# A change to a kernel

A Trainium2 kernel in raw Bass. Each change is traced through the code before it is run; then its result is given, and at the end why.

## The inputs

From the reference program:

~~~python
kernel_name = 'mk_cond_seq_d1_seqx_r2_8b4419'
_drawn_inputs = setup_inputs
def setup_inputs(seed: int=0):
    np.random.seed(seed)
    _w = jnp.asarray
    def _rec_inputs():
        import jax
        import jax.numpy as jnp
        _rk = jax.random.key(seed)
        x = -0.0003929 + 0.9999 * jax.random.normal(jax.random.fold_in(_rk, 1), (4, 1024, 512), jnp.float32)
        _lenS = 1024 - jax.random.randint(jax.random.fold_in(_rk, 7), (4,), 0, max(1, 1024 // 4) + 1, jnp.int32)
        _lenS2 = 1024 - jax.random.randint(jax.random.fold_in(_rk, 8), (4,), 0, max(1, 1024 // 4) + 1, jnp.int32)
        cond_256 = -0.0209273 + 1.04763 * jax.random.normal(jax.random.fold_in(_rk, 11), (4, 128), jnp.float32)
        return (x, cond_256)
    x, cond_256 = _rec_inputs()
    def _L0_cond_setup():
        import jax, jax.numpy as jnp
        import numpy as np
        EPS = 1e-06
        def act_quant(x):
            scale = 127.0 / jnp.clip(jnp.max(jnp.abs(x), axis=-1, keepdims=True), 1e-05, None)
            return jnp.clip(jnp.round(x * scale), -128.0, 127.0) / scale
        def weight_quant(w):
            scale = 1.0 / jnp.clip(jnp.mean(jnp.abs(w)), 1e-05, None)
            return jnp.clip(jnp.round(w * scale), -1.0, 1.0) / scale
        key = jax.random.key(seed)
        k0, k1, k2, k3, k4 = jax.random.split(key, 5)
        B, S, D, FF, C = (4, 2048, 512, 2048, 128)
        return {'x': jax.random.normal(k0, (B, S, D), jnp.float32), 'cond': jax.random.normal(k1, (B, C), jnp.float32), 'norm_w': jax.random.normal(k2, (D, C), jnp.float32) * 0.02, 'up_w': jax.random.normal(k3, (2 * FF, D), jnp.float32) * 0.02, 'down_w': jax.random.normal(k4, (D, FF), jnp.float32) * 0.02}
    _L0_cond_all = _L0_cond_setup()
    _L0_cond_in = {k: v for k, v in _L0_cond_all.items() if k in ('norm_w', 'up_w', 'down_w')}
    del _L0_cond_all
    return {'x': x, 'cond_256': cond_256, 'L0_cond_norm_w': _L0_cond_in['norm_w'], 'L0_cond_up_w': _L0_cond_in['up_w'], 'L0_cond_down_w': _L0_cond_in['down_w']}
def setup_inputs(seed=0):
    import zlib
    import numpy as np
    out = dict(_drawn_inputs(seed))
    spreads = {}
    factors = {}
    for name, (base, spread) in spreads.items():
        noise = np.random.default_rng([zlib.crc32(name.encode()), seed]).standard_normal(out[name].shape)
        drawn = base * np.exp(spread * noise) if base else spread * noise
        out[name] = jnp.asarray(drawn.astype(out[name].dtype))
    for name, factor in factors.items():
        out[name] = (out[name] * factor).astype(out[name].dtype)
    return out
~~~

## The kernel

This version passes the check below. Parts that the changes do not touch are left out, as marked.

~~~python
import math
from contextlib import ExitStack
import concourse.bass as bass
from concourse import mybir
P = 128
ALU = mybir.AluOpType
ACT = mybir.ActivationFunctionType
F32 = mybir.dt.float32
I32 = mybir.dt.int32
FP16 = mybir.dt.float16
BF16 = mybir.dt.bfloat16
AX = mybir.AxisListType
ROUND = 1.5 * 2.0 ** 23
EXPONENT = 0x7F800000
RSQRT_SEED = 0x5F3759DF
W_TOP = 2.0 ** 14
X_TOP = 2.0 ** 8
EPS = 1e-6
QMAX = 127.0
CLIP = 1e-5
OA21 = -1
OA22, OA11, OA12, OS3, OS1, OS2, OS4 = range(7)
XB11, XT1, XT2, XT3, XB21, XB22, XN4, XB12 = range(8)
NOP = 7
# ... lines 25 to 33 left out
):
    T, D = x_rows.shape
    NB, _, cols = x_cols.shape
    C, B = cond_t.shape
    J = up_t.shape[0]
    KT = D // P
    TB = T // NB
    HB = TB // 2
    TT = TB // P
    WJ = 2 * KT * P
    WO = NOP * 2 * P
    WA = 4 * 2 * P
    WS = 4 * 2 * P
    WL = WA + WS
    PAD = 2 * P
    XO = NOP * 2 * HB
    PER_B = NB // B
    DC = WJ // D
    ND = J // DC
    NJ = NB * J
    LS = 4
    RS = 3
    NV = 3
    NG = 2
    assert C == P and TB == 512 and D == 512 and cols == KT * TB and J == 16 and WJ == DC * D and NB == 8
    x_rows = x_rows.rearrange("(b p i) d -> b p (i d)", p=P, i=TT)
    out = out.rearrange("(b p i) d -> b p (i d)", p=P, i=TT)
    S_TILES = 10
    SUM_AT = (3, 5, 7, 9, 11, 13, 14, 15, 18, 20, 28, 30, 31, 33, 34, 35)
    SUM_EARLY = 8
    def in_seven(n):
        return n >= 2 * J or J <= n < J + S_TILES
    def sevens(n):
        return n - 2 * J + S_TILES if n >= 2 * J else min(max(n - J, 0), S_TILES)
    def made(c):
        if c == 0:
            return (XB11, XB12, XB21, XB22)
        if c == 1:
            return (XB11, XB12, XT1, XT2, XT3, XB21, XB22, XN4)
        return (XB11, XT1, XT2, XT3, XB21, XB22, XN4)
    def made_before(c):
        return sum(len(made(k)) for k in range(c))
    def made_at(c, k):
        return made_before(c) + made(c).index(k) + 1
    Q_ORDER = [*range(2, J), 0, 1]
    Q_AT = {j: k for k, j in enumerate(Q_ORDER)}
    Q_FIRST = 3
    Q_COUNT = (2, 1, 1) * 4
    def h_home(b, j):
        return J + j if j < 2 and b % 2 == 1 else j
    with ExitStack() as ctx:
        def sb(name, shape, dt):
            return ctx.enter_context(nc.sbuf_tensor(name, shape, dt))
        def sem(name):
            return ctx.enter_context(nc.semaphore(name))
        lo_dram = nc.dram_tensor("w_lo_dram", [J, P, WL], FP16, kind="Internal").ap()
# ... lines 90 to 92 left out
        dw = sb("dw", [P, J * D], BF16)
        sums = sb("sums", [P, 2 * WS], F32)
        xt = sb("xt", [P, KT, TB], F32)
        xs = sb("xs", [P, 2, D], F32)
        res = sb("res", [P, 2, D], F32)
# ... lines 98 to 106 left out
        raw = [q[:, k * 4 * TB:(k + 1) * 4 * TB].bitcast(F32) for k in range(RS)]
        junk = [q[:, 12 * TB + k * WJ:12 * TB + (k + 1) * WJ] for k in range(2)]
        down_sum_raw = [dw[:, k * 2 * WJ:(k + 1) * 2 * WJ].bitcast(F32) for k in range(4)]
        down_raw = [res[:, k, :] for k in range(2)]
        xs_first = h[:, 8 * TB:12 * TB]
        q_last = w_hi[:, 0:J * TB].bitcast(BF16)
        norm_sb = ta[:].rearrange("p a n -> p (a n)")
# ... lines 114 to 139 left out
        ps_v = ctx.enter_context(nc.psum_tensor("ps_v", [P, NV, TB], F32))
        ps_g = ctx.enter_context(nc.psum_tensor("ps_g", [P, NG, TB], F32))
        ps_y = ctx.enter_context(nc.psum_tensor("ps_y", [P, 2, TB], F32))
        ps_m = ctx.enter_context(nc.psum_tensor("ps_m", [P, TB], F32))
        consts_loaded = sem("consts_loaded")
        ident_ready = sem("ident_ready")
        up_loaded = [sem(f"up_loaded{k}") for k in range(RS)]
        sum_loaded = [sem("sum_loaded0"), sem("sum_loaded1")]
        down_sum_loaded = [sem(f"down_sum_loaded{k}") for k in range(4)]
        down_loaded = [sem("down_loaded0"), sem("down_loaded1")]
        xt_loaded = sem("xt_loaded")
        xs_first_loaded = sem("xs_first_loaded")
        xs_loaded = [sem("xs_loaded0"), sem("xs_loaded1")]
        res_loaded = [sem("res_loaded0"), sem("res_loaded1")]
# ... lines 154 to 174 left out
        ws_ready = sem("ws_ready")
# ... lines 176 to 181 left out
        d_pass = sem("d_pass")
        dw_ready = sem("dw_ready")
# ... lines 184 to 191 left out
        x_lo_ready = sem("x_lo_ready")
# ... lines 193 to 201 left out
        h_ready = sem("h_ready")
# ... lines 203 to 215 left out
        RS_STEPS = 11
        def spread_rs_at(c):
            return J // 2 + 1 if c == 1 else (c - 1) * J
        def rsqrt_at(c):
            return {1: 8, 2: 14, 3: J + 12}.get(c, (c - 2) * J + 11)
        def squares_at(c, i):
            return {1: 3, 2: 10, 3: J + 8}.get(c, (c - 2) * J + 6) + i
        def xs_tile(c, i):
            return (c - 1) * TT + i
        def y_tile(c, i):
            return c * TT + i
        def operand(k):
            return {
                XB11: xt[:, 0:2, 0:HB],
                XB12: xt[:, 0:2, HB:TB],
                XT1: ta[:],
                XT2: tb[:],
                XT3: xt[:, 0:2, HB:TB],
                XB21: xt[:, 2:4, 0:HB],
                XB22: xt[:, 2:4, HB:TB],
                XN4: ta[:],
            }[k]
        def x_at(c, k):
            if k == XB12:
                return (XT1 if c == 0 else XN4) * 2 * HB
            return ((c % 2) * NOP + k) * 2 * HB
        def wb(j):
            return PAD + j * WO
        def sum_tile(k):
            if k < SUM_EARLY:
                return w_lo[:, (k % LS) * WL + WA:(k % LS + 1) * WL]
            return xs[:, k % 2, :].bitcast(FP16)
        def sum_store(k):
            if k < SUM_EARLY:
                return sum_stored[k % LS], 16 * (k // LS + 1)
            return sum_stored[LS + k % 2], 16 * ((k - SUM_EARLY) // 2 + 1)
        block = ctx.enter_context(nc.Block())
        @block.sync
        def _(sp):
            def load_up(j):
                if j >= RS:
                    sp.wait_ge(w_ready, j - RS + 1)
                sp.dma_start(raw[j % RS], up_t[j]).then_inc(up_loaded[j % RS], 16)
            def store_lo(j):
                sp.wait_ge(w_ready, j + 1)
                sp.dma_start(lo_dram[j][:, 0:WA], w_lo[:, (j % LS) * WL:(j % LS) * WL + WA]).then_inc(lo_stored[j % LS], 16)
            def load_sum(k):
                if k >= 2:
                    sp.wait_ge(ws_ready, k - 1)
                sp.dma_start(sums[:, (k % 2) * WS:(k % 2 + 1) * WS], up_t[k]).then_inc(sum_loaded[k % 2], 16)
            def store_sum(k):
                stored, _ = sum_store(k)
                sp.wait_ge(ws_ready, k + 1)
                sp.dma_start(lo_dram[k][:, WA:WL], sum_tile(k)).then_inc(stored, 16)
            def load_lo(n):
# ... lines 271 to 283 left out
                    sp.dma_start(w_lo[:, at:at + WA], lo_dram[j][:, 0:WA]).then_inc(lo_loaded[n % LS], 16)
            def load_xt(c):
                if c >= 1:
                    sp.wait_ge(x_lo_ready, made_before(c))
                sp.dma_start(xt[:].rearrange("p k n -> p (k n)"), x_cols[c]).then_inc(xt_loaded, 16)
            def load_xs(c, i):
                t = xs_tile(c, i)
                if t >= 2:
                    sp.wait_ge(sumsq_ready, t - 1)
                if c in (3, 4) and i < 2:
                    stored, count = sum_store((SUM_EARLY if c == 3 else J - 2) + t % 2)
                    sp.wait_ge(stored, count)
                sp.dma_start(xs[:, t % 2, :], x_rows[c][:, i * D:(i + 1) * D]).then_inc(xs_loaded[t % 2], 16)
            def load_late(k):
                c, i = divmod(NB * TT - 6 + k, TT)
                sp.dma_start(res_late[k], x_rows[c][:, i * D:(i + 1) * D]).then_inc(late_loaded[k], 16)
            def store_late(k):
                u = NB * TT - 6 + k
                c, i = divmod(u, TT)
                sp.wait_ge(y_done, u + 1)
                sp.dma_start(out[c][:, i * D:(i + 1) * D], res_late[k]).then_inc(late_stored, 16)
            def load_res(c, i):
                u = y_tile(c, i)
                if u >= 2:
                    sp.wait_ge(y_stored[u % 2], 16 * (u // 2))
                sp.dma_start(res[:, u % 2, :], x_rows[c][:, i * D:(i + 1) * D]).then_inc(res_loaded[u % 2], 16)
            def store_y(c, i):
                u = y_tile(c, i)
                sp.wait_ge(y_done, u + 1)
                sp.dma_start(out[c][:, i * D:(i + 1) * D], res[:, u % 2, :]).then_inc(y_stored[u % 2], 16)
            def load_down_sum(k):
                if k >= 4:
                    sp.wait_ge(d_summed, k - 3)
                sp.dma_start(down_sum_raw[k % 4], down_t[:, k * WJ:(k + 1) * WJ]).then_inc(down_sum_loaded[k % 4], 16)
            def load_down(k):
                if k >= 2:
                    sp.wait_ge(dw_ready, k - 1)
                sp.dma_start(down_raw[k % 2], down_t[:, k * D:(k + 1) * D]).then_inc(down_loaded[k % 2], 16)
            sp.dma_start(cond_sb, cond_t).then_inc(consts_loaded, 16)
            sp.dma_start(norm_sb, norm_t).then_inc(consts_loaded, 16)
            sp.dma_start(xs_first, x_rows[0]).then_inc(xs_first_loaded, 16)
# ... lines 325 to 330 left out
            for n in range(NJ):
# ... lines 332 to 338 left out
                    if 9 <= j < 13:
                        load_down_sum(j - 9)
                for k in range(J):
                    if n == max(SUM_AT[k] - 3, 0):
                        load_sum(k)
                    if n == SUM_AT[k] + 1:
                        store_sum(k)
                if J - 2 <= n < J + 2:
                    load_down_sum(n - J + 6)
                if J + 3 <= n < J + 11:
                    load_down(2 * (n - J - 3))
                    load_down(2 * (n - J - 3) + 1)
                if j == 0 and 1 <= b < NB - 1:
                    load_xt(b + 1)
                for c in range(1, NB):
                    for i in range(TT):
                        if xs_tile(c, i) >= 2 and n == squares_at(c, i) - 1:
                            load_xs(c, i)
                if b >= 1 and j in (12, 13):
                    load_res(b - 1, j - 12)
                if b >= 2 and j < 4:
                    if j in (1, 2):
                        load_res(b - 2, j + 1)
                    store_y(b - 2, j)
                if b == NB - 1 and j in (4, 5, 6):
                    if j == 4:
                        sp.wait_ge(x_lo_ready, made_before(NB))
                    load_late(2 * (j - 4))
                    load_late(2 * (j - 4) + 1)
# ... lines 368 to 377 left out
        def _(pe):
            met = set()
            def product(n, op, xop, bank, half, start=False):
                b, j = divmod(n, J)
                if (b, xop) not in met:
                    met.add((b, xop))
                    pe.wait_ge(x_hi_ready, made_at(b, xop))
                    pe.wait_ge(x_lo_ready, made_at(b, xop))
                to = bank[:, half * HB:(half + 1) * HB]
                for kt in range(2):
                    wh = wb(j) + (op * 2 + kt) * P
                    if n == J + S_TILES and op == OA21:
                        wh = kt * P
                    wl = (n % LS) * WL + PAD + (op * 2 + kt) * P
                    xa = x_at(b, xop) + kt * HB
                    hi, lo = x_hi[:, xa:xa + HB], x_lo[:, xa:xa + HB]
                    pe.matmul(to, w_hi[:, wh:wh + P], hi, start=start and kt == 0, stop=False, skip_group_check=True)
                    pe.matmul(to, w_hi[:, wh:wh + P], lo, start=False, stop=False, skip_group_check=True)
                    last = pe.matmul(to, w_lo[:, wl:wl + P], hi, start=False, stop=(kt == 1), skip_group_check=True)
                return last
            def direct_first(n):
# ... lines 399 to 401 left out
                else:
                    pe.wait_ge(lo_loaded[n % LS], 16 * ((n - J) // LS + 1))
                    pe.wait_ge(a21_kept, 1)
                if n >= NG:
                    pe.wait_ge(g_ready, n - NG + 1)
                product(n, OA11, XB11, ps_g[:, n % NG, :], 0, start=True)
                product(n, OA11, XB12, ps_g[:, n % NG, :], 1)
                if n >= NV:
                    pe.wait_ge(h_ready, n - NV + 1)
                product(n, OA21, XB11, ps_v[:, n % NV, :], 0, start=True)
                product(n, OA21, XB12, ps_v[:, n % NV, :], 1)
            def direct_second(n):
                product(n, OA12, XB21, ps_g[:, n % NG, :], 0)
                product(n, OA12, XB22, ps_g[:, n % NG, :], 1).then_inc(gate_ready, 1)
                product(n, OA22, XB21, ps_v[:, n % NV, :], 0)
                product(n, OA22, XB22, ps_v[:, n % NV, :], 1).then_inc(val_ready, 1)
            def first_pair(n):
                pe.wait_ge(lo_loaded[n % LS], 16 * ((n - J) // LS + 1))
                if n < 3 * J:
                    pe.wait_ge(ws_ready, n % J + 1)
                if n >= NV:
                    pe.wait_ge(h_ready, n - NV + 1)
                bank = ps_v[:, n % NV, :]
                product(n, OA11, XB11, bank, 0, start=True)
                product(n, OS1, XT1, bank, 1).then_inc(pair_ready, 1)
            def second(n):
                pe.wait_ge(pair_copied, 2 * (sevens(n) + 1))
                product(n, OS2, XT2, ps_v[:, n % NV, :], 0).then_inc(u2_ready, 1)
            def third(n):
                pe.wait_ge(g_seeded, sevens(n) + 1)
                product(n, OS3, XT3, ps_v[:, n % NV, :], 0).then_inc(u3_ready, 1)
            def gates(n):
                bank = ps_g[:, n % NG, :]
                product(n, OA12, XB21, bank, 0)
                product(n, OS4, XB22, bank, 1).then_inc(gate_ready, 1)
            def fourth(n):
                pe.wait_ge(v2_ready, sevens(n) + 1)
                product(n, OA22, XN4, ps_v[:, n % NV, :], 0).then_inc(val_ready, 1)
            def turn(k, column):
                return pe.transpose(ps_y[:, 1, k * P:(k + 1) * P], column.to_broadcast([P, P]), ident[:])
            def turn_peak(j):
                pe.wait_ge(w_clamped, j + 1)
                if j >= 1:
                    pe.wait_ge(w_step, 2 * j - 1)
                turn(j % 2, peak[:, j % 2:j % 2 + 1]).then_inc(w_rows, 1)
            def spread_rs(c):
                pe.wait_ge(rs_ready, c + 1)
                if c >= 1:
                    pe.wait_ge(xn_ready, c * KT)
                if c >= 3:
                    pe.wait_ge(scaled_ready, (c - 2) * J)
                for i in range(TT):
                    last = pe.transpose(ps_m[:, i * P:(i + 1) * P], rs[:, i:i + 1].to_broadcast([P, P]), ident[:])
                last.then_inc(rs_rows, 1)
            def turn_max(b):
                pe.wait_ge(h_max_ready, (b + 1) * J)
                pe.wait_ge(xn_ready, min(b + 3, NB) * KT)
                pe.wait_ge(scaled_ready, b * J)
                for i in range(TT):
                    last = pe.transpose(ps_m[:, i * P:(i + 1) * P], h_max[:, i * P:(i + 1) * P], ident[:])
                last.then_inc(max_rows, 1)
            def spread_scale(b):
                pe.wait_ge(scale_ready, b + 1)
                for i in range(TT):
                    last = pe.transpose(ps_m[:, i * P:(i + 1) * P], row_scale[:, i:i + 1].to_broadcast([P, P]), ident[:])
                last.then_inc(scale_rows, 1)
            def down(b, i):
                if i == 0:
                    pe.wait_ge(q_ready, (b + 1) * J)
                    if b == 0:
                        pe.wait_ge(dw_ready, 2 * ND)
                if y_tile(b, i) >= 2:
                    pe.wait_ge(y_done, y_tile(b, i) - 1)
                for j in range(J):
                    last = pe.matmul(ps_y[:, i % 2, :], q[:, j * TB + i * P:j * TB + (i + 1) * P],
                                     dw[:, j * D:(j + 1) * D], start=(j == 0), stop=(j == J - 1))
                last.then_inc(y_ready, 1)
# ... lines 479 to 490 left out
            for n in range(NJ + 1):
# ... lines 492 to 497 left out
                if seven_before:
                    third(n - 1)
                    gates(n - 1)
                if b == 0 and j + 2 < J:
                    turn_peak(j + 2)
                if seven:
                    second(n)
                if seven_before:
                    fourth(n - 1)
                if n < NJ and not seven:
                    direct_second(n)
                if n == NJ:
                    break
                if n == J + 3:
                    pe.wait_ge(d_sum_ready, 1)
# ... lines 513 to 530 left out
            def last_down(j, i):
                return pe.matmul(banks[i], q_last[:, j * TB + i * P:j * TB + (i + 1) * P],
                                 dw[:, j * D:(j + 1) * D], start=(j == 0), stop=(j == J - 1))
            def quantized(j):
                if j % 2 == 0:
                    pe.wait_ge(q_ready, (NB - 1) * J + j // 2 + 1)
                else:
                    pe.wait_ge(q_act_ready, (j + 1) // 2)
# ... lines 539 to 549 left out
        def _(act):
            def copies(n):
                act.wait_ge(pair_ready, sevens(n) + 1)
                act.wait_ge(g_ready, n - NG + 1)
                act.copy(ps_g[:, n % NG, 0:HB], ps_v[:, n % NV, 0:HB]).then_inc(pair_copied, 1)
                if sevens(n) >= 2:
                    act.wait_ge(v2_ready, sevens(n) - 1)
                act.copy(p5[:, sevens(n) % 2, :], ps_v[:, n % NV, HB:TB]).then_inc(pair_copied, 1)
            def gelu(n):
                act.wait_ge(gate_ready, n + 1)
                if n < J:
                    act.wait_ge(w_unscaled, n + 1)
                if n >= 3:
                    act.wait_ge(h_max_ready, n - 2)
                act.activation(g[:, n % 3, :], ps_g[:, n % NG, :], ACT.Gelu,
                               scale=w_unscale[:, n % J:n % J + 1]).then_inc(g_ready, 1)
            def absolute(n):
                b, j = divmod(n, J)
                at = h_home(b, j) * TB
                act.wait_ge(h_ready, n + 1)
                act.activation(g[:, n % 3, :], h[:, at:at + TB], ACT.Abs).then_inc(h_abs_ready, 1)
            def square(c, i):
                if i == 0 and c >= 1:
                    act.wait_ge(rs_ready, c)
                if c == 0:
                    act.wait_ge(xs_first_loaded, 16)
                    tile, done = xs_first[:, i * D:(i + 1) * D], sumsq_first
                else:
                    t = xs_tile(c, i)
                    act.wait_ge(xs_loaded[t % 2], 16 * (t // 2 + 1))
                    tile, done = xs[:, t % 2, :], sumsq_ready
                act.activation(tile, tile, ACT.Square, accum_out=sumsq[:, i:i + 1]).then_inc(done, 1)
            def high(c, k):
                if k in (XB11, XB12):
                    act.wait_ge(xn_ready, c * KT + 2)
                elif k in (XB21, XB22):
                    act.wait_ge(xn_ready, c * KT + 4)
                else:
                    act.wait_ge(t_ready, (c - 1) * 4 + {XT1: 1, XT2: 2, XT3: 3, XN4: 4}[k])
                if c >= 2:
                    act.wait_ge(val_ready, 2 * J if (c, k) == (2, XN4) else (c - 1) * J)
                at = x_at(c, k)
                act.copy(x_hi[:, at:at + 2 * HB].rearrange("p (a n) -> p a n", a=2), operand(k)).then_inc(x_hi_ready, 1)
            def weight_bound(j):
                act.wait_ge(up_loaded[j % RS], (j // RS + 1) * 16)
                if j >= 2:
                    act.wait_ge(w_rows, j - 1)
                act.activation(junk[j % 2], raw[j % RS], ACT.Abs,
                               accum_out=peak[:, j % 2:j % 2 + 1]).then_inc(w_peak, 1)
            def weight_high(j):
                act.wait_ge(w_scaled, j + 1)
                act.activation(w_hi[:, wb(j) - PAD:wb(j) - PAD + WA], raw[j % RS], ACT.Copy,
                               scale=w_scale[:, j:j + 1]).then_inc(w_hi_ready, 1)
            def keep_a21():
                act.wait_ge(val_ready, 1)
                act.wait_ge(w_hi_ready, S_TILES + 1)
                act.copy(w_hi[:, 0:PAD], w_hi[:, wb(S_TILES) - PAD:wb(S_TILES)]).then_inc(a21_kept, 1)
            def sum_high(k):
                if k == S_TILES - 1:
                    act.wait_ge(a21_kept, 1)
                act.wait_ge(s_step, 4 * (k + 1))
                act.wait_ge(val_ready, k + 2 if k < S_TILES else J + min(k + 2, J))
                act.activation(w_hi[:, wb(k) + WA - PAD:wb(k) + WO], sums[:, (k % 2) * WS:(k % 2 + 1) * WS], ACT.Copy,
                               scale=w_scale[:, k:k + 1]).then_inc(ws_hi_ready, 1)
            def sum_down(k):
                act.wait_ge(down_sum_loaded[k % 4], (k // 4 + 1) * 16)
                if k >= 2:
                    act.wait_ge(d_summed, k - 1)
                act.activation(junk[k % 2], down_sum_raw[k % 4], ACT.Abs,
                               accum_out=d_sums[:, k:k + 1]).then_inc(d_summed, 1)
            square(0, 0)
            square(0, 1)
            weight_bound(0)
            weight_bound(1)
            weight_high(0)
            high(0, XB11)
            high(0, XB12)
            high(0, XB21)
            high(0, XB22)
            weight_high(1)
            weight_bound(2)
            for n in range(NJ + 2):
                b, j = divmod(n, J)
                if n < NJ and in_seven(n):
                    copies(n)
                if n >= 2:
                    absolute(n - 2)
                if 1 <= n < NJ + 1:
                    gelu(n - 1)
                if b == 0:
                    if j + 2 < J:
                        weight_high(j + 2)
                    if j + 3 < J:
                        weight_bound(j + 3)
                    if j == 12:
                        high(1, XB11)
                        high(1, XB12)
# ... lines 647 to 673 left out
                    for i in range(TT):
                        if n == squares_at(c, i):
                            square(c, i)
                if J - 2 <= n < J + 2:
                    sum_down(2 * (n - J + 2))
                    sum_down(2 * (n - J + 2) + 1)
            for j in range(1, J, 2):
                at = h_home(NB - 1, j) * TB
                act.wait_ge(scaled_ready, (NB - 1) * J + j + 1)
                act.activation(h[:, at:at + TB], h[:, at:at + TB], ACT.Copy, bias=ROUND).then_inc(round_step, 1)
                act.wait_ge(round_step, (j + 1) // 2)
                act.activation(q_last[:, j * TB:(j + 1) * TB], h[:, at:at + TB], ACT.Copy,
                               bias=-ROUND).then_inc(q_act_ready, 1)
        @block.gpsimd
        def _(pool):
            pool.memset(ident[:], 0.0).then_inc(ident_ready, 1)
            pool.wait_ge(ident_ready, 1)
            pool.affine_select(out=ident[:], in_=ident[:], compare_op=ALU.not_equal, fill=1.0, base=0,
                               pattern=[[-1, P]], channel_multiplier=1).then_inc(ident_ready, 1)
            def sum_weights(k):
                a21, a22, a11, a12 = [sums[:, (k % 2) * WS + i * 2 * P:(k % 2) * WS + (i + 1) * 2 * P] for i in range(4)]
                pool.wait_ge(sum_loaded[k % 2], (k // 2 + 1) * 16)
                pool.tensor_tensor(a22, a21, a22, ALU.add).then_inc(s_step, 1)
                pool.wait_ge(s_step, 4 * k + 1)
                pool.tensor_tensor(a21, a11, a21, ALU.subtract).then_inc(s_step, 1)
                pool.wait_ge(s_step, 4 * k + 2)
                pool.tensor_tensor(a11, a22, a11, ALU.subtract).then_inc(s_step, 1)
                pool.wait_ge(s_step, 4 * k + 3)
                pool.tensor_tensor(a12, a12, a11, ALU.subtract).then_inc(s_step, 1)
            def weight_clamp(j):
                pool.wait_ge(w_peak, j + 1)
                at = peak[:, j % 2:j % 2 + 1]
                pool.tensor_scalar(at, at, 2.0 ** -100, 2.0 ** 110, ALU.max, ALU.min).then_inc(w_clamped, 1)
            def weight_unscale(j):
                pool.wait_ge(w_scaled, j + 1)
                if j == 0:
                    pool.wait_ge(cs_step, 5)
                pool.tensor_scalar(w_unscale[:, j:j + 1], p2[:, j % 2:j % 2 + 1], cs_unscale[:], None,
                                   ALU.mult).then_inc(w_unscaled, 1)
            def quantize_down(k):
                part = down_raw[k % 2]
                pool.wait_ge(down_loaded[k % 2], (k // 2 + 1) * 16)
                pool.tensor_scalar(part, part, d_scale[:], ROUND, ALU.mult, ALU.add).then_inc(d_pass, 1)
                pool.wait_ge(d_pass, 2 * k + 1)
                pool.tensor_scalar(part, part, -ROUND, 1.0, ALU.add, ALU.mult).then_inc(d_pass, 1)
                pool.wait_ge(d_pass, 2 * k + 2)
                pool.tensor_scalar(dw[:, k * D:(k + 1) * D], part, 1.0, -1.0, ALU.min, ALU.max).then_inc(dw_ready, 1)
            weight_clamp(0)
            weight_clamp(1)
            weight_unscale(0)
            weight_clamp(2)
            weight_unscale(1)
            for n in range(SUM_AT[-1]):
                if n + 3 < J:
                    weight_clamp(n + 3)
                if n + 2 < J:
                    weight_unscale(n + 2)
                for k in range(J):
                    if n + 1 == SUM_AT[k]:
                        sum_weights(k)
                if n == J + 4:
                    pool.wait_ge(d_scale_ready, 1)
                    for k in range(J):
                        quantize_down(k)
        @block.vector
        def _(dve):
            def power_of_two(slot, step, count, top, scale):
                a, p = peak_all[:, slot:slot + 1], p2[:, slot:slot + 1]
                dve.wait_ge(step, count)
                dve.tensor_scalar(p.bitcast(I32), a.bitcast(I32), EXPONENT, None, ALU.bitwise_and).then_inc(step, 1)
                dve.wait_ge(step, count + 1)
                return dve.tensor_scalar(scale.bitcast(I32), p.bitcast(I32), -1.0,
                                         float((254 << 23) + int(math.log2(top)) * (1 << 23)), ALU.mult, ALU.add)
            def weight_scale(j):
                slot = j % 2
                dve.wait_ge(w_rows, j + 1)
                dve.tensor_reduce(peak_all[:, slot:slot + 1], ps_y[:, 1, slot * P:(slot + 1) * P], AX.X,
                                  ALU.max).then_inc(w_step, 1)
                if j >= 2:
                    dve.wait_ge(w_unscaled, j - 1)
                power_of_two(slot, w_step, 2 * j + 1, W_TOP, w_scale[:, j:j + 1]).then_inc(w_scaled, 1)
            def weight_low(j):
                dve.wait_ge(w_scaled, j + 1)
                dve.wait_ge(w_hi_ready, j + 1)
                if j >= LS:
                    dve.wait_ge(val_ready, j - LS + 1)
                    dve.wait_ge(lo_stored[j % LS], 16 * (j // LS))
                dve.scalar_tensor_tensor(out=w_lo[:, (j % LS) * WL:(j % LS) * WL + WA], in0=raw[j % RS],
                                         scalar=w_scale[:, j:j + 1], in1=w_hi[:, wb(j) - PAD:wb(j) - PAD + WA],
                                         op0=ALU.mult, op1=ALU.subtract).then_inc(w_ready, 1)
            def sum_low(k):
                dve.wait_ge(ws_hi_ready, k + 1)
                if LS <= k < SUM_EARLY:
                    stored, count = sum_store(k - LS)
                    dve.wait_ge(stored, count)
                if k >= SUM_EARLY:
                    dve.wait_ge(sumsq_ready, 2 * TT if k < S_TILES else 3 * TT)
                if k >= SUM_EARLY + 2:
                    stored, count = sum_store(k - 2)
                    dve.wait_ge(stored, count)
                dve.scalar_tensor_tensor(out=sum_tile(k), in0=sums[:, (k % 2) * WS:(k % 2 + 1) * WS],
                                         scalar=w_scale[:, k:k + 1], in1=w_hi[:, wb(k) + WA - PAD:wb(k) + WO],
                                         op0=ALU.mult, op1=ALU.subtract).then_inc(ws_ready, 1)
# ... lines 777 to 805 left out
            def norm(c, kt):
                dve.wait_ge(rs_rows, c + 1)
                dve.wait_ge(xt_loaded, (c + 1) * 16)
                at = kt * B + c // PER_B
                dve.scalar_tensor_tensor(out=xt[:, kt, :], in0=xt[:, kt, :], scalar=cs[:, at:at + 1], in1=ps_m[:],
                                         op0=ALU.mult, op1=ALU.mult).then_inc(xn_ready, 1)
# ... lines 812 to 830 left out
            def low(c, k):
                at = x_at(c, k)
                dve.wait_ge(x_hi_ready, made_at(c, k))
                dve.tensor_tensor(x_lo[:, at:at + 2 * HB].rearrange("p (a n) -> p a n", a=2), operand(k),
                                  x_hi[:, at:at + 2 * HB].rearrange("p (a n) -> p a n", a=2),
                                  ALU.subtract).then_inc(x_lo_ready, 1)
            def seed_gate(n):
                dve.wait_ge(u2_ready, sevens(n) + 1)
                dve.tensor_tensor(ps_g[:, n % NG, HB:TB], ps_v[:, n % NV, 0:HB], p5[:, sevens(n) % 2, :],
                                  ALU.add).then_inc(g_seeded, 1)
            def second_val(n):
                dve.wait_ge(u3_ready, sevens(n) + 1)
                dve.tensor_tensor(ps_v[:, n % NV, HB:TB], ps_v[:, n % NV, 0:HB], p5[:, sevens(n) % 2, :],
                                  ALU.add).then_inc(v2_ready, 1)
            def hidden(n):
                b, j = divmod(n, J)
                at = h_home(b, j) * TB
                dve.wait_ge(val_ready, n + 1)
                dve.wait_ge(g_ready, n + 1)
                if b >= 1 and j >= 2:
                    dve.wait_ge(q_ready, (b - 1) * J + Q_AT[j] + 1)
                if b >= 2 and j < 2:
                    dve.wait_ge(q_ready, (b - 2) * J + Q_AT[j] + 1)
                dve.scalar_tensor_tensor(out=h[:, at:at + TB], in0=ps_v[:, n % NV, :],
                                         scalar=w_unscale[:, j:j + 1], in1=g[:, n % 3, :],
                                         op0=ALU.mult, op1=ALU.mult).then_inc(h_ready, 1)
            def peak_of(n):
                b, j = divmod(n, J)
                dve.wait_ge(h_abs_ready, n + 1)
                if j == 0:
                    if b >= 1:
                        dve.wait_ge(max_rows, b)
                    dve.tensor_copy(h_max[:], g[:, n % 3, :]).then_inc(h_max_ready, 1)
                else:
                    dve.wait_ge(h_max_ready, n)
                    dve.tensor_tensor(h_max[:], g[:, n % 3, :], h_max[:], ALU.max).then_inc(h_max_ready, 1)
            def row_scales(b):
                dve.wait_ge(max_rows, b + 1)
                dve.tensor_reduce(row_max[:], ps_m[:].rearrange("p (i n) -> p i n", i=TT), AX.X,
                                  ALU.max).then_inc(row_step, 1)
                dve.wait_ge(row_step, 3 * b + 1)
                dve.tensor_scalar(row_max[:], row_max[:], CLIP, None, ALU.max).then_inc(row_step, 1)
                dve.wait_ge(row_step, 3 * b + 2)
                dve.reciprocal(row_rec[:], row_max[:]).then_inc(row_step, 1)
                dve.wait_ge(row_step, 3 * b + 3)
                dve.tensor_scalar(row_scale[:], row_rec[:], QMAX, None, ALU.mult).then_inc(scale_ready, 1)
            def row_dequant(b):
                if b == 0:
                    dve.wait_ge(d_step, 5)
                dve.tensor_scalar(dequant[:, b % 2, :], row_max[:], 1.0 / QMAX, d_mean[:], ALU.mult,
                                  ALU.mult).then_inc(dequant_ready, 1)
            def scaled(b, j):
                at = h_home(b, j) * TB
                dve.wait_ge(scale_rows, b + 1)
                dve.tensor_tensor(h[:, at:at + TB], h[:, at:at + TB], ps_m[:], ALU.mult).then_inc(scaled_ready, 1)
            def rounded(b, j, to):
                at = h_home(b, j) * TB
                dve.wait_ge(scaled_ready, b * J + (Q_AT[j] if b < NB - 1 else j) + 1)
                if 1 <= b < NB - 1:
                    dve.wait_ge(y_ready, b * TT)
                dve.tensor_scalar(to[:, j * TB:(j + 1) * TB], h[:, at:at + TB], ROUND, ROUND, ALU.add,
                                  ALU.subtract).then_inc(q_ready, 1)
# ... lines 893 to 907 left out
            dve.wait_ge(cs_step, 1)
            dve.tensor_reduce(peak[:, 2:3], cs_raw, AX.X, ALU.max, apply_absolute_value=True).then_inc(cs_peak, 1)
            dve.wait_ge(cs_rows, 1)
            dve.tensor_reduce(peak_all[:, 2:3], ps_y[:, 1, 2 * P:3 * P], AX.X, ALU.max).then_inc(cs_step, 1)
            dve.wait_ge(cs_step, 2)
            dve.tensor_scalar(peak_all[:, 2:3], peak_all[:, 2:3], 2.0 ** -100, 2.0 ** 110, ALU.max,
                              ALU.min).then_inc(cs_step, 1)
            power_of_two(2, cs_step, 3, X_TOP, cs_scale[:]).then_inc(cs_scaled, 1)
            dve.tensor_scalar(cs_unscale[:], p2[:, 2:3], 1.0 / (W_TOP * X_TOP), None, ALU.mult).then_inc(cs_step, 1)
            dve.wait_ge(cs_scaled, 1)
            dve.tensor_scalar(cs[:], cs_raw, cs_scale[:], None, ALU.mult).then_inc(cs_scaled, 1)
            for i in range(2, TT):
                tile = xs_first[:, i * D:(i + 1) * D]
# ... lines 921 to 930 left out
            low(0, XB12)
            norm(0, 2)
            norm(0, 3)
            weight_scale(1)
            low(0, XB21)
            low(0, XB22)
            weight_low(1)
            for n in range(NJ + 2):
                b, j = divmod(n, J)
                if 1 <= b < NB and j == 2:
                    row_scales(b - 1)
                if n >= 2:
                    hidden(n - 2)
                if 1 <= n < NJ + 1 and in_seven(n - 1):
                    second_val(n - 1)
                if n >= 2:
                    peak_of(n - 2)
# ... lines 948 to 952 left out
                    tiles = Q_ORDER[sum(Q_COUNT[:k]):sum(Q_COUNT[:k + 1])]
                for t in tiles:
                    scaled(b - 1, t)
                if b == 0 and j + 2 < J:
                    weight_scale(j + 2)
                if n < NJ and in_seven(n):
                    seed_gate(n)
                for t in tiles:
                    rounded(b - 1, t, q)
                if b == 0:
                    if j + 2 < J:
                        weight_low(j + 2)
                    if j == 10:
                        norm(1, 0)
                        norm(1, 1)
# ... lines 968 to 986 left out
                if n == 2 * J:
                    low(2, XN4)
                for k in range(J):
                    if n == SUM_AT[k]:
                        sum_low(k)
                if b == 1 and j == 2:
                    dve.wait_ge(d_summed, ND)
                    dve.tensor_reduce(d_sum[:], d_sums[:], AX.X, ALU.add).then_inc(d_sum_ready, 1)
                if b == 1 and j == 4:
                    dve.wait_ge(d_rows, 1)
# ... lines 997 to 1000 left out
                    dve.wait_ge(d_step, 2)
                    dve.tensor_reduce(d_total[:], ps_y[:, 1, 3 * P:4 * P], AX.X, ALU.add).then_inc(d_step, 1)
                    dve.wait_ge(d_step, 3)
                    dve.scalar_tensor_tensor(out=d_total[:], in0=d_one[:], scalar=float(P), in1=d_total[:],
                                             op0=ALU.mult, op1=ALU.add).then_inc(d_step, 1)
                    dve.wait_ge(d_step, 4)
                    dve.tensor_scalar(d_mean[:], d_total[:], 1.0 / (J * P * D), CLIP, ALU.mult,
                                      ALU.max).then_inc(d_step, 1)
                    dve.wait_ge(d_step, 5)
                    dve.reciprocal(d_scale[:], d_mean[:]).then_inc(d_scale_ready, 1)
# ... lines 1011 to 1046 left out
def kernel(x, cond_256, L0_cond_norm_w, L0_cond_up_w, L0_cond_down_w):
# ... lines 1048 to 1053 left out
    S0, S1, D = x.shape
    FF = down.shape[1]
    TB, KT, J = 512, D // 128, FF // 128
# ... lines 1057 to 1067 left out
    for name, a in laid.items():
        a = _np.ascontiguousarray(a)
        arrays[f"in_{name}_dram"] = a
        args.append(nc.dram_tensor(f"in_{name}_dram", a.shape, _mybir.dt.from_np(a.dtype), kind="ExternalInput").ap())
    args.append(nc.dram_tensor("out_0_dram", rows.shape, _mybir.dt.float32, kind="ExternalOutput").ap())
# ... lines 1073 to 1076 left out
~~~

## The check

Each version is built for the chip and then run in the instruction-level simulator with its race detector on. The run must end, and the outputs must be finite and agree with the reference within bounds. A version can fail by a data race, a semaphore race, a deadlock, NaN or inf, wrong values, a read of memory that it has not written, or a refusal by the build. The simulator fills memory that was never written with NaN and refuses most reads of bytes that still belong to an earlier tile. The race detector takes semaphore waits and drains, with what follows from them, as order. Queue order serves between TensorE's matmuls and transposes, except in the row-tile case below; on another engine it does not order a compute instruction's write after an earlier compute instruction's read, whatever the distance. It also counts as data races, when nothing orders them, two engines on one PSUM bank and 32-partition quadrant, reads included; two matmuls from different row tiles of one tiling mode into one bank and quadrant; and two Pool instructions in which different Q7 cores both read or both write the same 16 partitions, the cores being counted from each operand's start partition. A wait on an engine's compute instruction covers its earlier compute instructions. Most reads of SBUF or PSUM bytes last written under another tensor's name are refused, padding included.

## Change 1, to the kernel above

~~~diff
--- before.py
+++ after.py
@@ -59,7 +59,7 @@
     x_rows = x_rows.rearrange("(b p i) d -> b p (i d)", p=P, i=TT)
     out = out.rearrange("(b p i) d -> b p (i d)", p=P, i=TT)
     S_TILES = 10
-    SUM_AT = (3, 5, 7, 9, 11, 13, 14, 15, 18, 20, 28, 30, 31, 33, 34, 35)
+    SUM_AT = (3, 5, 6, 8, 9, 11, 12, 14, 17, 19, 31, 32, 35, 36, 39, 40)
     SUM_EARLY = 8
     def in_seven(n):
         return n >= 2 * J or J <= n < J + S_TILES
@@ -107,7 +107,7 @@
         raw = [q[:, k * 4 * TB:(k + 1) * 4 * TB].bitcast(F32) for k in range(RS)]
         junk = [q[:, 12 * TB + k * WJ:12 * TB + (k + 1) * WJ] for k in range(2)]
         down_sum_raw = [dw[:, k * 2 * WJ:(k + 1) * 2 * WJ].bitcast(F32) for k in range(4)]
-        down_raw = [res[:, k, :] for k in range(2)]
+        down_raw = [res[:, 0, :], res[:, 1, :], *[sums[:, k * D:(k + 1) * D] for k in range(4)]]
         xs_first = h[:, 8 * TB:12 * TB]
         q_last = w_hi[:, 0:J * TB].bitcast(BF16)
         norm_sb = ta[:].rearrange("p a n -> p (a n)")
@@ -146,7 +146,7 @@
         up_loaded = [sem(f"up_loaded{k}") for k in range(RS)]
         sum_loaded = [sem("sum_loaded0"), sem("sum_loaded1")]
         down_sum_loaded = [sem(f"down_sum_loaded{k}") for k in range(4)]
-        down_loaded = [sem("down_loaded0"), sem("down_loaded1")]
+        down_loaded = [sem(f"down_loaded{k}") for k in range(6)]
         xt_loaded = sem("xt_loaded")
         xs_first_loaded = sem("xs_first_loaded")
         xs_loaded = [sem("xs_loaded0"), sem("xs_loaded1")]
@@ -217,9 +217,9 @@
         def spread_rs_at(c):
             return J // 2 + 1 if c == 1 else (c - 1) * J
         def rsqrt_at(c):
-            return {1: 8, 2: 14, 3: J + 12}.get(c, (c - 2) * J + 11)
+            return {1: 8, 2: 14, 3: J + 12, 4: 2 * J + 15}.get(c, (c - 2) * J + 11)
         def squares_at(c, i):
-            return {1: 3, 2: 10, 3: J + 8}.get(c, (c - 2) * J + 6) + i
+            return {1: 3, 2: 10, 3: J + 8, 4: 2 * J + 11}.get(c, (c - 2) * J + 6) + i
         def xs_tile(c, i):
             return (c - 1) * TT + i
         def y_tile(c, i):
@@ -262,6 +262,8 @@
             def load_sum(k):
                 if k >= 2:
                     sp.wait_ge(ws_ready, k - 1)
+                if k >= S_TILES:
+                    sp.wait_ge(dw_ready, J)
                 sp.dma_start(sums[:, (k % 2) * WS:(k % 2 + 1) * WS], up_t[k]).then_inc(sum_loaded[k % 2], 16)
             def store_sum(k):
                 stored, _ = sum_store(k)
@@ -284,7 +286,7 @@
                     sp.dma_start(w_lo[:, at:at + WA], lo_dram[j][:, 0:WA]).then_inc(lo_loaded[n % LS], 16)
             def load_xt(c):
                 if c >= 1:
-                    sp.wait_ge(x_lo_ready, made_before(c))
+                    sp.wait_ge(x_lo_ready, made_before(c) - (1 if c >= 2 else 0))
                 sp.dma_start(xt[:].rearrange("p k n -> p (k n)"), x_cols[c]).then_inc(xt_loaded, 16)
             def load_xs(c, i):
                 t = xs_tile(c, i)
@@ -316,9 +318,11 @@
                     sp.wait_ge(d_summed, k - 3)
                 sp.dma_start(down_sum_raw[k % 4], down_t[:, k * WJ:(k + 1) * WJ]).then_inc(down_sum_loaded[k % 4], 16)
             def load_down(k):
-                if k >= 2:
-                    sp.wait_ge(dw_ready, k - 1)
-                sp.dma_start(down_raw[k % 2], down_t[:, k * D:(k + 1) * D]).then_inc(down_loaded[k % 2], 16)
+                if 2 <= k < 6:
+                    sp.wait_ge(ws_ready, S_TILES)
+                if k >= 6:
+                    sp.wait_ge(dw_ready, k - 5)
+                sp.dma_start(down_raw[k % 6], down_t[:, k * D:(k + 1) * D]).then_inc(down_loaded[k % 6], 16)
             sp.dma_start(cond_sb, cond_t).then_inc(consts_loaded, 16)
             sp.dma_start(norm_sb, norm_t).then_inc(consts_loaded, 16)
             sp.dma_start(xs_first, x_rows[0]).then_inc(xs_first_loaded, 16)
@@ -339,15 +343,15 @@
                     if 9 <= j < 13:
                         load_down_sum(j - 9)
                 for k in range(J):
-                    if n == max(SUM_AT[k] - 3, 0):
+                    if n == max(SUM_AT[k] - (3 if k < S_TILES else 2), 0):
                         load_sum(k)
-                    if n == SUM_AT[k] + 1:
+                    if n == SUM_AT[k] + 2:
                         store_sum(k)
                 if J - 2 <= n < J + 2:
                     load_down_sum(n - J + 6)
-                if J + 3 <= n < J + 11:
-                    load_down(2 * (n - J - 3))
-                    load_down(2 * (n - J - 3) + 1)
+                for k in range(J):
+                    if n == (J + 2 if k < 2 else J + 5 if k < 6 else J + 3 + k // 2):
+                        load_down(k)
                 if j == 0 and 1 <= b < NB - 1:
                     load_xt(b + 1)
                 for c in range(1, NB):
@@ -402,14 +406,14 @@
                 else:
                     pe.wait_ge(lo_loaded[n % LS], 16 * ((n - J) // LS + 1))
                     pe.wait_ge(a21_kept, 1)
+                if n >= NV:
+                    pe.wait_ge(h_ready, n - NV + 1)
+                product(n, OA21, XB11, ps_v[:, n % NV, :], 0, start=True)
+                product(n, OA21, XB12, ps_v[:, n % NV, :], 1)
                 if n >= NG:
                     pe.wait_ge(g_ready, n - NG + 1)
                 product(n, OA11, XB11, ps_g[:, n % NG, :], 0, start=True)
                 product(n, OA11, XB12, ps_g[:, n % NG, :], 1)
-                if n >= NV:
-                    pe.wait_ge(h_ready, n - NV + 1)
-                product(n, OA21, XB11, ps_v[:, n % NV, :], 0, start=True)
-                product(n, OA21, XB12, ps_v[:, n % NV, :], 1)
             def direct_second(n):
                 product(n, OA12, XB21, ps_g[:, n % NG, :], 0)
                 product(n, OA12, XB22, ps_g[:, n % NG, :], 1).then_inc(gate_ready, 1)
@@ -469,7 +473,7 @@
                 if i == 0:
                     pe.wait_ge(q_ready, (b + 1) * J)
                     if b == 0:
-                        pe.wait_ge(dw_ready, 2 * ND)
+                        pe.wait_ge(dw_ready, J)
                 if y_tile(b, i) >= 2:
                     pe.wait_ge(y_done, y_tile(b, i) - 1)
                 for j in range(J):
@@ -498,14 +502,14 @@
                 if seven_before:
                     third(n - 1)
                     gates(n - 1)
-                if b == 0 and j + 2 < J:
-                    turn_peak(j + 2)
                 if seven:
                     second(n)
                 if seven_before:
                     fourth(n - 1)
                 if n < NJ and not seven:
                     direct_second(n)
+                if b == 0 and j + 2 < J:
+                    turn_peak(j + 2)
                 if n == NJ:
                     break
                 if n == J + 3:
@@ -617,6 +621,9 @@
                     act.wait_ge(d_summed, k - 1)
                 act.activation(junk[k % 2], down_sum_raw[k % 4], ACT.Abs,
                                accum_out=d_sums[:, k:k + 1]).then_inc(d_summed, 1)
+            def low_down(k):
+                act.wait_ge(d_pass, 2 * k + 2)
+                act.activation(dw[:, k * D:(k + 1) * D], down_raw[k % 6], ACT.Copy, bias=-ROUND).then_inc(dw_ready, 1)
             square(0, 0)
             square(0, 1)
             weight_bound(0)
@@ -626,21 +633,21 @@
             high(0, XB12)
             high(0, XB21)
             high(0, XB22)
-            weight_high(1)
-            weight_bound(2)
             for n in range(NJ + 2):
                 b, j = divmod(n, J)
                 if n < NJ and in_seven(n):
                     copies(n)
+                if b == 0 and n >= 1:
+                    gelu(n - 1)
                 if n >= 2:
                     absolute(n - 2)
-                if 1 <= n < NJ + 1:
+                if 1 <= n < NJ + 1 and b >= 1:
                     gelu(n - 1)
                 if b == 0:
+                    if j + 1 < J:
+                        weight_high(j + 1)
                     if j + 2 < J:
-                        weight_high(j + 2)
-                    if j + 3 < J:
-                        weight_bound(j + 3)
+                        weight_bound(j + 2)
                     if j == 12:
                         high(1, XB11)
                         high(1, XB12)
@@ -674,6 +681,9 @@
                     for i in range(TT):
                         if n == squares_at(c, i):
                             square(c, i)
+                if J + 5 <= n < J + 13:
+                    low_down(2 * (n - J - 5))
+                    low_down(2 * (n - J - 5) + 1)
                 if J - 2 <= n < J + 2:
                     sum_down(2 * (n - J + 2))
                     sum_down(2 * (n - J + 2) + 1)
@@ -711,23 +721,19 @@
                 pool.tensor_scalar(w_unscale[:, j:j + 1], p2[:, j % 2:j % 2 + 1], cs_unscale[:], None,
                                    ALU.mult).then_inc(w_unscaled, 1)
             def quantize_down(k):
-                part = down_raw[k % 2]
-                pool.wait_ge(down_loaded[k % 2], (k // 2 + 1) * 16)
+                part = down_raw[k % 6]
+                pool.wait_ge(down_loaded[k % 6], (k // 6 + 1) * 16)
                 pool.tensor_scalar(part, part, d_scale[:], ROUND, ALU.mult, ALU.add).then_inc(d_pass, 1)
                 pool.wait_ge(d_pass, 2 * k + 1)
-                pool.tensor_scalar(part, part, -ROUND, 1.0, ALU.add, ALU.mult).then_inc(d_pass, 1)
-                pool.wait_ge(d_pass, 2 * k + 2)
-                pool.tensor_scalar(dw[:, k * D:(k + 1) * D], part, 1.0, -1.0, ALU.min, ALU.max).then_inc(dw_ready, 1)
+                pool.tensor_scalar(part, part, ROUND + 1.0, ROUND - 1.0, ALU.min, ALU.max).then_inc(d_pass, 1)
             weight_clamp(0)
             weight_clamp(1)
             weight_unscale(0)
-            weight_clamp(2)
-            weight_unscale(1)
             for n in range(SUM_AT[-1]):
-                if n + 3 < J:
-                    weight_clamp(n + 3)
+                if n + 1 < J:
+                    weight_unscale(n + 1)
                 if n + 2 < J:
-                    weight_unscale(n + 2)
+                    weight_clamp(n + 2)
                 for k in range(J):
                     if n + 1 == SUM_AT[k]:
                         sum_weights(k)
@@ -931,16 +937,22 @@
             low(0, XB12)
             norm(0, 2)
             norm(0, 3)
-            weight_scale(1)
             low(0, XB21)
             low(0, XB22)
-            weight_low(1)
             for n in range(NJ + 2):
                 b, j = divmod(n, J)
                 if 1 <= b < NB and j == 2:
                     row_scales(b - 1)
+                if b == 0 and j + 1 < J:
+                    weight_scale(j + 1)
                 if n >= 2:
                     hidden(n - 2)
+                if b == 0:
+                    for k in range(J):
+                        if n == SUM_AT[k] + 1:
+                            sum_low(k)
+                    if j + 1 < J:
+                        weight_low(j + 1)
                 if 1 <= n < NJ + 1 and in_seven(n - 1):
                     second_val(n - 1)
                 if n >= 2:
@@ -953,15 +965,11 @@
                     tiles = Q_ORDER[sum(Q_COUNT[:k]):sum(Q_COUNT[:k + 1])]
                 for t in tiles:
                     scaled(b - 1, t)
-                if b == 0 and j + 2 < J:
-                    weight_scale(j + 2)
                 if n < NJ and in_seven(n):
                     seed_gate(n)
                 for t in tiles:
                     rounded(b - 1, t, q)
                 if b == 0:
-                    if j + 2 < J:
-                        weight_low(j + 2)
                     if j == 10:
                         norm(1, 0)
                         norm(1, 1)
@@ -987,7 +995,7 @@
                 if n == 2 * J:
                     low(2, XN4)
                 for k in range(J):
-                    if n == SUM_AT[k]:
+                    if b >= 1 and n == SUM_AT[k] + 1:
                         sum_low(k)
                 if b == 1 and j == 2:
                     dve.wait_ge(d_summed, ND)
~~~

### Trace

1. The hunks, in order.
   - `SUM_AT` gets new times; k=10..15 move to 31, 32, 35, 36, 39, 40.
   - `down_raw` grows from two `res` slots to six: `res` 0 and 1, plus four pieces of `sums`. There are six `down_loaded` semaphores.
   - `rsqrt_at(4)` becomes 47 and `squares_at(4, i)` becomes 43+i.
   - `load_sum(k>=10)` waits `dw_ready` for J.
   - `load_xt(c>=2)` waits one less on `x_lo_ready`.
   - `load_down` has new waits and new times. `load_sum` for k>=10 goes two trips ahead, and `store_sum` goes two trips after.
   - In PE `direct_first`, the ps_v products come before the ps_g ones. `down` waits `dw_ready` for J, and `turn_peak` moves after `direct_second`.
   - ACT gains `low_down`. Weight steps run one trip later, and `gelu` precedes `absolute` in b=0.
   - Pool: `quantize_down` has two passes, and the weight steps are shifted.
   - DVE: `weight_scale(j+1)` comes first, then `weight_low(j+1)`, and `sum_low` runs at `SUM_AT+1`.

2. Does the weight pipeline deadlock? In DVE trip j, `weight_scale(j+1)` waits `w_rows` j+2, which is `turn_peak(j+1)` at PE trip j-1. That needs `direct_second(j-1)`, so `w_ready` j (DVE trip j-2, presumably in the partly omitted `direct_first`), `h_ready` j-3 (hidden(j-4), DVE trip j-2) and `g_ready` j-2.
   The clamp is Pool trip j-1, after `weight_unscale(j)`, which needs `weight_scale(j)` from DVE trip j-1. `weight_bound(j+1)` is ACT trip j-1, after gelu(j-2), absolute(j-3) and `weight_high(j)`, all fed by DVE trip j-1 or earlier.
   First trip: Pool clamps 0 and 1 before its loop and DVE takes `weight_scale(1)` at n=0. Last: `weight_scale(15)` at n=14. No cycle appears. The call site of `keep_a21` is left out; it needs `weight_high(10)`, now at ACT trip 9.

3. Can `gelu(n-1)` before `absolute(n-2)` spoil g? gelu(n-1) writes slot (n-1)%3, last held by tile n-4. `act.wait_ge(h_max_ready, n - 2)` inside gelu gives peak_of(n-4) done. This closes.

4. Do the sum tiles block SP? `load_sum(2)` at SP trip 3 waits `ws_ready` 1, which is `sum_low(0)` at DVE trip 4. That needs weight tile 5, whose load must be issued by SP trip 3; the `load_up` call is left out, but the old order already needed two ahead.
   For k=6, SP trip 9 waits `sum_low(4)` at DVE 10, which needs `store_sum(0)` at SP 5. The last, `load_sum(15)` at SP 38, waits `sum_low(13)` at DVE 37. `store_sum(15)` at 42 serves tile 47. Nothing closes a cycle in the printed lines.

5. Do the `xs` tiles meet? `load_xs(4, 0)` is at SP 42, and t=12 waits the store of k=14, issued at SP 41. `load_xs(4, 1)` at 43 waits that of k=15, issued at 42. The squares run at ACT 43..46 and rsqrt at 47, before the spread at PE 48. This closes.

6. Are the `sums` pieces free for the down weights? WS=1024, so `sums` holds 2048 fp32 = 4·D, which fits exactly. `load_down(2..5)` at SP 21 waits `sp.wait_ge(ws_ready, S_TILES)`: `sum_low(9)` is done, hence also `sum_high(9)` and the Pool sums. In the other direction `load_sum(10)` waits `dw_ready` 16. Both directions close.

7. Is the new arithmetic legal and right? Pool clamps in place to [ROUND-1, ROUND+1], then ACT Copy with `bias=-ROUND` writes bf16 values -1, 0 or 1. All operands are in SBUF. `low_down(k)` waits `d_pass` 2k+2, the second pass. Overwriting `dw` comes after d_summed → d_sum → d_scale, so the raw sums are already read. This closes.

8. Does the down ring progress? `low_down(0,1)` is at ACT 21; `low_down(12,13)` is at ACT 27 and `low_down(14,15)` at 28. `load_down(k>=6)` waits `dw_ready` k-5, so `load_down(12)` at SP 25 waits 7, from ACT 24. It moves.

9. What protects `res` from the residual loads? `res[:, 0]` carries k=0, 6, 12 and `res[:, 1]` carries 1, 7, 13. `load_res(0, 0)` comes at b=1, j=12, which is SP trip 28; u=0 skips `if u >= 2`, so the function has no wait at all. It writes `res[:, 0]` by DMA. Tile 12 in that slot is rewritten by Pool and read by `low_down(12)`, which would need SP to know `dw_ready` 13.

10. What has SP waited for by then?
   - `load_down(15)` at trip 26 gave `dw_ready` 10 only.
   - `load_xs(3, 3)` at trip 26 gave `sumsq_ready` 10, from ACT trip 25.
   - `load_sum(10)`, with its wait for 16, is at `SUM_AT[10] - 2` = 29, one trip after `load_res(0, 0)`.
   - In the old schedule `load_sum(12)` at trip 28, ahead of `load_res`, waited `ws_ready` 11. That implied Pool's `sum_weights(10)`, which follows every `quantize_down`. That cover is gone: no `load_sum` or `store_sum` falls on trips 22 to 28.

11. Could `load_lo` carry the order indirectly? Its body and call site are partly left out. With four slots and a load four ahead, SP 28 would wait `val_ready` 29 at most. `direct_first(28)` waits `g_ready` 27 and `h_ready` 26. gelu(26) is in ACT trip 27, but `low_down(12)` comes later in that trip. So even that wait does not cover the read; only a still longer lookahead would. `down(0, 0)` with its `dw_ready` wait cannot precede, since its 16 `q_ready` steps end at DVE trip 30. `load_res(0, 1)` at trip 29 is covered by the `load_sum(10)` wait; slot 0 is not. The Trainium skill's DMA page names the completion semaphore as the ordering a kernel author has, and here SP waits on no semaphore that shows the earlier readers finished.

12. Is the shorter `load_xt` wait safe? XN4's operand is `ta`, not `xt`, so dropping its `low` is plausible. Whether its producer reads `xt` after the last counted `low` lies in the omitted `difference`. This is left open.

13. Does the `direct_first` swap harm a bank? ps_v and ps_g keep their own waits ahead of their products, each with `start=True` on the first. `turn_peak` keeps its `w_step` wait before writing ps_y bank 1. Both close.

14. Weighing: no deadlock and no numerical fault were found in printed lines. The leading fault is the DMA of `load_res(0, 0)` into `res[:, 0]` at SP trip 28, unordered with Pool's second pass and the ACT read of down tile 12. Typical timing may leave the values right, but the detector goes by order. The remaining doubt is an omitted `load_lo` wait. The forecast is a data race.

Verdict before the run: it fails with a data race (chance of passing: 24 in 100).

### Result

The version failed with a data race.

~~~text
RaceCondition: Single-core race (core 0)
WRITE(res) without proper synchronization with prior op WRITE(res) which is Pool instruction #104, but this WRITE is only synchronized with Pool instructions through #99. The current op is SDMA packets on HWDGE queue of SP (qSPDynamicHW) engines 0,1,2,3,4,5,6,7,8,9,10,11,12,13,14,15 (#109 on engine 0).
Prior Instruction I-9536 :  PL TensorScalarPtr wait:S[down_loaded0]>=48 out=[dt.float32@res_set:[[1024, 128], [1, 512]]] in=[dt.float32@res_set:[[1024, 128], [1, 512]], dt.float32@d_scale_set:[[1, 128], [1, 1]], 12582912] op0=AluOpType.mult reverse0=False op1=AluOpType.add reverse1=False apply_transpose=False is_tensor_scalar_addr=False is_scalar_tensor_tensor=False is_tensor_tensor_scan=False negate_second_output=False  update:S[d_pass]++1
Current Instruction I-284 :  SP DMACopy out=[dt.float32@res_set:[[1024, 128], [1, 512]]] in=[dt.float32@in_x_rows_dram_set:[[2048, 128], [1, 512]]] queue=qSPDynamicHW mode=Copy oob_is_err=True cce_op=AluOpType.bypass single_packet=False ant_dge_precooked=True  update:S[res_loaded0]+=16
~~~

## Trying a fix

Steps 9 and 10 found it. The refused DMA is `load_res(0, 0)`, update `res_loaded0`. Pool #104, waiting `down_loaded0` for 48 = 16·(12 // 6 + 1), is the first pass of down tile 12, while SP's knowledge ends at Pool #99. The repair must supply `dw_ready` 13 for tile 12 before `load_res(0, 0)`; `load_res(0, 1)` is already covered by the `load_sum(10)` wait.

~~~diff
--- before.py
+++ after.py
@@ -309,4 +309,6 @@
                 if u >= 2:
                     sp.wait_ge(y_stored[u % 2], 16 * (u // 2))
+                else:
+                    sp.wait_ge(dw_ready, J - 3 + u)
                 sp.dma_start(res[:, u % 2, :], x_rows[c][:, i * D:(i + 1) * D]).then_inc(res_loaded[u % 2], 16)
             def store_y(c, i):
~~~

`dw_ready` 13 comes from `low_down(12)`, which waited for both Pool passes, so every earlier reader and writer of `res[:, 0]` is ordered before the DMA; 14 does the same for slot 1. The new wait holds SP trip 28 for ACT trip 27, whose down loads were issued by trip 25. `load_sum(10)` already demands 16 one trip later, so a deadlock looks unlikely. Faults hidden later, or in left-out loads, remain the risk. Chance of passing: 82 in 100.

The patched version passed the check.

The run confirms that `dw_ready` 13 orders `load_res(0, 0)` after tile 12 and that the wait at SP trip 28 closes no deadlock; the patched version was not run on a chip. The count of 14 for slot 1 was not tested alone: at trip 29 `load_sum(10)`, which comes first, already waits for 16. The patch cures the fault with the smallest counts that serve. It keeps the whole change and gives up only a residual load that may start before ACT has read its slot's last down tile.

## Why change 1 failed

The deciding rule is the check's own: a DMA's write must be ordered, by semaphore waits or drains and what follows from them, after another engine's earlier reads and writes of the same bytes. The Trainium skill's DMA page says that DMA engines do not wait on semaphores: the wait must stand on the issuing sequencer, here SP, before the DMA.

Before the change, `load_sum(12)` protected these lines, as step 10 says. It stood ahead of `load_res` in trip 28, and Pool was then the last reader of the `res` slots.

A chip could be harmed: the residual may land before Pool or ACT finishes tile 12, corrupting the weights or the residual. How often was not measured.

The trace in hindsight. Steps 9 and 10 decided it, and they hold: slot 0, tile 12, no wait for u=0, and `dw_ready` 10 as the last cover.

The message pairs the DMA with tile 12's first Pool pass, while step 14 named the second pass and the ACT read; neither of those is ordered either.

Step 2 leaned on omitted `direct_first` lines, step 4 on the omitted `load_up` call, and step 11 on omitted `load_lo` and the omitted tile selection. The result settles step 11's doubt: no hidden wait covered the write. Step 12's shorter `load_xt` wait is untouched by the repair, so the patched version keeps it; the check accepts it there.

To carry over. When a staging ring is deepened or other loads are rescheduled, check every load that reuses the ring's buffers without a wait of its own: recount what its queue has waited for by then, including cover it borrowed from a load that has moved.
